# A change to a kernel

A Trainium2 kernel in raw Bass. Each change is traced through the code before it is run; then its result is given, and at the end why.

## The inputs

From the reference program:

~~~python
kernel_name = 'mk_flamingo_gated_d1_seqx_r2_5f55a1'
~~~

The reference program's inputs, by name, type and shape:

~~~text
x: float32 [8, 512, 512]
ctx_1024: float32 [8, 512, 512]
g_xattn: float32 [1]
g_ffn: float32 [1]
L0_xattn_wqg: float32 [512]
L0_xattn_bqg: float32 [512]
L0_xattn_wkg: float32 [512]
L0_xattn_bkg: float32 [512]
L0_xattn_wvg: float32 [512]
L0_xattn_bvg: float32 [512]
L0_xattn_wql: float32 [512]
L0_xattn_bql: float32 [512]
L0_xattn_wkl: float32 [512]
L0_xattn_bkl: float32 [512]
L0_xattn_wvl: float32 [512]
L0_xattn_bvl: float32 [512]
L0_xattn_wp: float32 [512]
L0_xattn_bp: float32 [512]
L0_ffn_w1: float32 [2048, 512]
L0_ffn_b1: float32 [2048]
L0_ffn_w2: float32 [512, 2048]
L0_ffn_b2: float32 [512]
~~~

## The kernel

This version passes the check below. Parts that the changes do not touch are left out, as marked.

~~~python
from contextlib import ExitStack
import concourse.bass as bass
from concourse import mybir
P = 128
F32 = mybir.dt.float32
BF16 = mybir.dt.bfloat16
ALU = mybir.AluOpType
ACT = mybir.ActivationFunctionType
AX = mybir.AxisListType
RMAX = bass.bass_isa.ReduceOp.max
EPS = 1e-5
QP = 127.0
MIN_RANGE = 1e-6
MAGIC = 12582912.0
def gated_xattn_ffn(nc, x, ctx, ctxT, gates, cols, bp, b2, wk, bk_blocks, wk_blocks, bq_rows, w1T, w2T, out):
    B, N, D = x.shape
    HID = w1T.shape[1]
    NH = D // P
    NT = N // P
    KH = HID // P
    T = B * NT
    SCALE = float(D) ** -0.5
    PIECES = 8
    PW = NH * HID // PIECES
    SLOTS = 3
    CH = 4
    CW = KH // CH * N
# ... lines 28 to 34 left out
    w2_v = w2T.rearrange("(q k p) n -> q p k n", p=P, q=PIECES)
    spill = nc.dram_tensor("spilled_hidden", (SPILLED * CH, P, CW), F32, kind="Internal").ap()
    with ExitStack() as es:
        def sb(name, shape, dt):
            return es.enter_context(nc.sbuf_tensor(name, shape, dt))
        def sem(name):
            return es.enter_context(nc.semaphore(name))
        X = sb("X", [P, B, NT, D], F32)
        w1q = sb("w1q", [P, NH * HID], BF16)
        w2q = sb("w2q", [P, KH * D], BF16)
        ring = sb("ring", [P, SLOTS * CH, CW], F32)
        mid = sb("mid", [P, 3072], F32)
        ident = sb("ident", [P, P], F32)
        identb = sb("identb", [P, P], BF16)
        colv = sb("colv", [P, 9 * NH + KH], F32)
        tg = sb("tg", [P, 2], F32)
        st = sb("st", [P, NT, 6], F32)
        ln = sb("ln", [P, 5, NT], F32)
        ve1 = sb("ve1", [P, NT], F32)
        nmean1 = sb("nmean1", [P, NT], F32)
        rstd1 = sb("rstd1", [P, NT], F32)
        nmr1 = sb("nmr1", [P, NT], F32)
        half = sb("half", [P, T], F32)
# ... lines 58 to 63 stand in the diff
        Z = sb("Z", [P, 2 * NH], F32)
        rZ = sb("rZ", [P, 2 * NH], F32)
        rw = sb("rw", [P, 2 * NH], F32)
        sums = sb("sums", [P, T], F32)
        nmean = sb("nmean", [P, T], F32)
        ssq = sb("ssq", [P, T], F32)
        mxd = sb("mxd", [P, T], F32)
        rstd = sb("rstd", [P, T], F32)
        hmax = sb("hmax", [P, B * CH], F32)
        bias1 = sb("bias1", [P, KH], F32)
        sc = sb("sc", [P, 24], F32)
        (W1MAX, W1ALL, SW1, ISW1, W2MAX, W2ALL, SW2, ISW2, XMAX, XALL, XROOT, SX, ISX, S1,
         HMAX, HALL, SH, ISH, S2, PHALF) = (sc[:, i:i + 1] for i in range(20))
        w1max4, w2max4 = hmax[:, 0:4], hmax[:, 4:8]
# ... lines 78 to 85 left out
        q_sb = cut(NT * D).rearrange("p (i h d) -> p i h d", i=NT, h=NH)
        sq_sb = cut(NT * D).rearrange("p (i d) -> p i d", i=NT)
        S_sb = cut(2 * D).rearrange("p (j e) -> p j e", e=P)
        E_sb = cut(2 * D).rearrange("p (j e) -> p j e", e=P)
        dg_sb = cut(2 * D).rearrange("p (j e) -> p j e", e=P)
        M_sb = cut(D).rearrange("p (h e) -> p h e", h=NH)
        L_sb = cut(P)
        ones = cut(P)
        sel = cut(40)
        w_stage = flat[:, 2 * CH * CW:]
        w2f = w2q[:, :].bitcast(F32)
        Tn_sb = w2f[:, 0:1024].rearrange("p (j e) -> p j e", e=P)
        W2o = w2f[:, 1024:2048].rearrange("p (j e) -> p j e", e=P)
        bvb = w2f[:, 2048:3072].rearrange("p (j e) -> p j e", e=P)
        c_sb = w2f[:, 3072:3584]
        Tl_sb = w2f[:, 3584:4096].rearrange("p (h e) -> p h e", h=NH)
        wk_rows = w2f[:, 0:1024].rearrange("p (j e) -> p j e", e=P)
        Rh = mid[:, 0:1024]
        wkm = mid[:, 1024:2048]
        ksum = mid[:, 2048:2560].rearrange("p (h e) -> p h e", h=NH)
        bpt = mid[:, 2560:3072]
        xqT = mid[:, :].bitcast(BF16).rearrange("p (s k n) -> p s k n", s=SLOTS, k=NH)
        b2t = mid[:, 0:512]
        hq = w1q[:, :].rearrange("p (c k n) -> p c k n", c=CH, n=N)
        WQ, BQ, WV, BV = \
            [[colv[:, (4 * g + c) * NH:(4 * g + c + 1) * NH] for g in range(2)] for c in range(4)]
        WP = colv[:, 8 * NH:9 * NH]
# ... lines 113 to 120 stand in the diff
        O_BANK = [5, 6, 7, 5]
        psX = PS[:, 4:6, :].bitcast(BF16).rearrange("p a (k n) -> p (a k) n", n=N)
        cols_in, gates_in, wk_in, bp_in, blocks_in, b2_in = (sem(n) for n in
            ("cols_in", "gates_in", "wk_in", "bp_in", "blocks_in", "b2_in"))
        x_in = [sem(f"x_in{s}") for s in range(2)]
        k_in = [sem(f"k_in{s}") for s in range(2)]
        cT_in = [sem(f"cT_in{s}") for s in range(2)]
        w1_in = sem("w1_in")
        w2_in = sem("w2_in")
        zeroed = sem("zeroed")
        ident_ready = sem("ident_ready")
        consts = sem("consts")
        tanh_ready = sem("tanh_ready")
        setup = sem("setup")
        bn_done, ln_step, ln1_done, pow_done, nmr_done = (sem(n) for n in
            ("bn_done", "ln_step", "ln1_done", "pow_done", "nmr_done"))
        q_done, ks_step, g_done, sk_done, rh_done = (sem(n) for n in
            ("q_done", "ks_step", "g_done", "sk_done", "rh_done"))
        a_step, aT_done, L_done, r_done = (sem(n) for n in ("a_step", "aT_done", "L_done", "r_done"))
        gw_done, s_done, nb_done, exp_done = (sem(n) for n in ("gw_done", "s_done", "nb_done", "exp_done"))
        rz_done, rw_done, dg_done, t_done, tn_done, tl_done = (sem(n) for n in
            ("rz_done", "rw_done", "dg_done", "t_done", "tn_done", "tl_done"))
# ... lines 143 to 148 stand in the diff
        xs_step, xs_pow, scales = (sem(n) for n in ("xs_step", "xs_pow", "scales"))
        y_done, xq_done, xT_done, xqT_done = (sem(n) for n in ("y_done", "xq_done", "xT_done", "xqT_done"))
        h_done, gelu_done, hm_done = (sem(n) for n in ("h_done", "gelu_done", "hm_done"))
        spilled = [sem(f"spilled{s}") for s in range(SLOTS)]
        back_in = [[sem(f"back_in{s}_{c}") for c in range(CH)] for s in range(SLOTS)]
        hs_step, hscale = sem("hs_step"), sem("hscale")
        b2_done, xb_done, hy_done, hq_done = (sem(n) for n in ("b2_done", "xb_done", "hy_done", "hq_done"))
        hq_used = [sem(f"hq_used{c}") for c in range(CH)]
# ... lines 157 to 168 stand in the diff
                    body(SLOTS * j + s, s, j, False)
            for g in range(B // SLOTS * SLOTS, B):
                body(g, g % SLOTS, g // SLOTS, g == B - 1)
        def positions(eng, body):
            with eng.Fori(0, 2) as j:
                for k in range(SLOTS):
                    body(SLOTS * j + k, j * -SPILLED + (SPILLED + k), (SPILLED + k) % SLOTS, j,
                         j if k % 2 == 0 else j * -1 + 1)
            for p in range(2 * SLOTS, B):
                body(p, (p + SPILLED) % B, (p + SPILLED) % SLOTS, p // SLOTS, p % 2)
# ... lines 179 to 208 stand in the diff
                    sp.dma_start(spill[g * CH + c], ring[:, (g % SLOTS) * CH + c, :]).then_inc(spilled[g % SLOTS], 16)
            for p in range(B):
                if p + SLOTS < B:
                    g, s = (p + SLOTS + SPILLED) % B, (p + SPILLED) % SLOTS
                    for c in range(CH):
                        sp.wait_ge(hq_done, CH * p + c + 1)
                        if p == 0 and c == 0:
                            for n in range(SLOTS):
                                sp.wait_ge(spilled[n], 16 * CH * len(range(n, SPILLED, SLOTS)))
                        sp.dma_start(ring[:, s * CH + c, :], spill[g * CH + c]).then_inc(back_in[s][c], 16)
                if p >= 1:
                    g = (p - 1 + SPILLED) % B
                    sp.wait_ge(out_done, NT * (p + 1))
                    sp.dma_start(out_v[g], X[:, g, :, :]).then_inc(stored, 16)
            g = (B - 1 + SPILLED) % B
            for i in range(NT):
                sp.wait_ge(out_done, NT * B + i + 1)
                sp.dma_start(out_v[g, :, i, :], X[:, g, i, :]).then_inc(stored, 16)
            sp.wait_ge(stored, 16 * (B - 1 + NT))
        @block.gpsimd
        def _(pool):
            nc.gpsimd.memset(ident[:, :], 0.0).then_inc(zeroed, 1)
            nc.gpsimd.memset(L_sb[0:40, :], 0.0).then_inc(zeroed, 1)
            nc.gpsimd.memset(Rh[0:40, :], 0.0).then_inc(zeroed, 1)
            nc.gpsimd.memset(sel[:, 0:32], 0.0)
            nc.gpsimd.memset(sel[:, 32:40], 1.0)
            nc.gpsimd.memset(ones, 1.0)
            nc.gpsimd.memset(half[:, :], -0.5)
            nc.gpsimd.memset(PHALF, 0.5)
            for s in range(2):
                nc.gpsimd.memset(k_sb[s][:, :, :, P:HEAD], 1.0).then_inc(consts, 1)
# ... lines 240 to 290 stand in the diff
            pool.wait_ge(mxd_done, B)
            for n, q in enumerate((3, 2, 0, 1)):
                w = w_stage[:, q * CW:(q + 1) * CW]
                nc.gpsimd.tensor_scalar(w, w, ISW2, MAGIC, ALU.mult, ALU.add).then_inc(w2y_done, 1)
                pool.wait_ge(w2y_done, n + 1)
                nc.gpsimd.tensor_scalar(w2q[:, q * CW:(q + 1) * CW], w, -MAGIC, 1.0,
                                        ALU.add, ALU.mult).then_inc(w2q_done, 1)
            pool.wait_ge(hs_step, 1)
            nc.gpsimd.partition_all_reduce(HALL, HMAX, P, RMAX).then_inc(h_all, 1)
            pool.wait_ge(b2_done, 1)
            def position(p, g, s, turn, par):
                xg = X[:, g, :, :]
                nc.gpsimd.tensor_tensor(xg, xg, b2t.rearrange("p (i d) -> p i d", i=1).to_broadcast([P, NT, D]),
                                        ALU.add).then_inc(xb_done, 1)
            positions(pool, position)
        @block.scalar
        def _(act):
            act.dma_start(colv[:, :], cols).then_inc(cols_in, 16)
            act.dma_start(tg[:, :], gates.to_broadcast([P, 2])).then_inc(gates_in, 16)
            act.dma_start(wk_rows.rearrange("p j e -> p (j e)"), wk.to_broadcast([P, 2 * D])).then_inc(wk_in, 16)
            act.dma_start(bpt, bp.to_broadcast([P, D])).then_inc(bp_in, 16)
            act.wait_ge(zeroed, 3)
            act.dma_start(Rh[0:8, :], bk_blocks).then_inc(blocks_in, 16)
            act.dma_start(wkm[32:40, :], wk_blocks).then_inc(blocks_in, 16)
# ... lines 315 to 364 stand in the diff
                act.wait_ge(spilled[s], 16 * CH * turn)
                for h in range(KH):
                    c = h // (KH // CH)
                    if h == 0 and s == 0:
                        act.wait_ge(hm_done, CH * SLOTS * turn)
                    if h == 0 and s > 0:
                        act.wait_ge(hm_done, (turn * SLOTS) * CH)
# ... lines 372 to 374 left out
                    nc.scalar.activation(ring[:, s * CH + c, (h % CH) * N:(h % CH + 1) * N], PS[:, h % 4, :], ACT.Gelu,
                                         scale=S1, bias=bias1[:, h:h + 1]).then_inc(gelu_done, 1)
            groups(act, group)
            act.wait_ge(h_done, KH * B)
            act.dma_start(b2t, b2.to_broadcast([P, D])).then_inc(b2_in, 16)
            act.wait_ge(hscale, 1)
            def position(p, g, s, turn, par):
                for c in range(CH):
                    act.wait_ge(back_in[s][c], 16 * turn)
                    r = ring[:, s * CH + c, :]
                    nc.scalar.activation(r, r, ACT.Copy, scale=ISH, bias=MAGIC).then_inc(hy_done, 1)
            positions(act, position)
        @block.vector
        def _(dve):
# ... lines 389 to 393 left out
            for g in range(2):
                for h in range(NH):
                    j = NH * g + h
                    V.tensor_scalar(W2o[:, j, :], wk_rows[:, j, :], WQ[g][:, h:h + 1], None, ALU.mult)
                    V.tensor_scalar(bvb[:, j, :], ones, BV[g][:, h:h + 1], None, ALU.mult)
                V.tensor_scalar(nbq[:, NH * g:NH * g + NH], BQ[g], float(N), None, ALU.mult)
            dve.wait_ge(tanh_ready, 1)
            for g in range(2):
                V.tensor_scalar(wp2[:, NH * g:NH * g + NH], WP, 2.0, tg[:, 0:1], ALU.mult, ALU.mult)
            dve.wait_ge(bp_in, 16)
            V.tensor_scalar(bpt, bpt, tg[:, 0:1], None, ALU.mult)
            dve.wait_ge(ident_ready, 1)
            V.tensor_copy(identb[:, :], ident[:, :]).then_inc(setup, 1)
            def statistics(b, s):
# ... lines 408 to 414 stand in the diff
                V.tensor_tensor(ln[:, 2], st[:, :, 2], st[:, :, 5], ALU.add).then_inc(ln_step, 1)
                dve.wait_ge(ln_step, 5 * b + 3)
                V.tensor_tensor(ln[:, 3], ln[:, 1], ln[:, 1], ALU.mult).then_inc(ln_step, 1)
                V.tensor_scalar(ln[:, 4], ln[:, 2], 1.0 / D, EPS, ALU.mult, ALU.add).then_inc(ln_step, 1)
                V.tensor_scalar(nmean1[:, :], ln[:, 0], -0.5, None, ALU.mult).then_inc(ln1_done, 1)
                dve.wait_ge(ln_step, 5 * b + 5)
# ... lines 421 to 443 stand in the diff
                for j in range(2 * NH):
                    V.tensor_tensor_reduce(S_sb[:, j, :], S_sb[:, j, :], psR[:, j, :], 1.0, -3.0e38, ALU.add, ALU.max,
                                           mx[:, j:j + 1]).then_inc(s_done, 1)
                dve.wait_ge(s_done, 8 * b + 8)
                V.tensor_scalar(nb[:, :], mx[:, :], -SCALE, None, ALU.mult).then_inc(nb_done, 1)
# ... lines 449 to 509 stand in the diff
                V.tensor_reduce(w2max4[:, k:k + 1], w_stage[:, k * CW:(k + 1) * CW], AX.X, ALU.max,
# ... lines 511 to 522 stand in the diff
                if not (isinstance(g, int) and g == 0):
# ... lines 524 to 530 stand in the diff
                    V.tensor_scalar(yt[:, i, :], X[:, g, i, :],
                                    nmean[:, bass.ds(4 * g + i, 1)], rstd[:, bass.ds(4 * g + i, 1)],
                                    ALU.add, ALU.mult).then_inc(y_done, 1)
                dve.wait_ge(y_done, 4 * g + 4)
                V.tensor_scalar(xq, yt.rearrange("p i d -> p (i d)"), MAGIC, MAGIC, ALU.add,
                                ALU.subtract).then_inc(xq_done, 1)
# ... lines 537 to 539 left out
            def group_max(g, s, c):
                dve.wait_ge(gelu_done, KH * g + (c + 1) * KH // CH)
                V.tensor_reduce(hmax[:, bass.ds(CH * g + c, 1)], ring[:, s * CH + c, :], AX.X, ALU.max,
                                apply_absolute_value=True).then_inc(hm_done, 1)
# ... lines 544 to 548 left out
            V.tensor_reduce(W2MAX, w2max4, AX.X, ALU.max).then_inc(w2_step, 1)
            dve.wait_ge(w2_all, 1)
            V.tensor_scalar(SW2, W2ALL, MIN_RANGE, 1.0 / QP, ALU.max, ALU.mult).then_inc(w2_step, 1)
            dve.wait_ge(w2_step, 6)
            V.reciprocal(ISW2, SW2).then_inc(w2_step, 1)
# ... lines 554 to 563 left out
            dve.wait_ge(hm_done, B * CH)
            V.tensor_reduce(HMAX, hmax[:, :], AX.X, ALU.max).then_inc(hs_step, 1)
            dve.wait_ge(h_all, 1)
            V.tensor_scalar(SH, HALL, MIN_RANGE, 1.0 / QP, ALU.max, ALU.mult).then_inc(hs_step, 1)
            dve.wait_ge(hs_step, 2)
            V.reciprocal(ISH, SH).then_inc(hscale, 1)
            V.scalar_tensor_tensor(S2, SH, SW2, tg[:, 1:2], ALU.mult, ALU.mult).then_inc(hs_step, 1)
            dve.wait_ge(hs_step, 3)
            dve.wait_ge(b2_in, 16)
            V.tensor_scalar(b2t, b2t, S2, None, ALU.mult).then_inc(b2_done, 1)
            def finish(p, g, par):
                dve.wait_ge(xb_done, p + 1)
                dve.wait_ge(hq_used[CH - 1], p + 1)
                for i in range(NT):
                    xi = X[:, g, i, :]
                    V.scalar_tensor_tensor(xi, PS[:, par * NT + i, :], S2, xi,
                                           ALU.mult, ALU.add).then_inc(out_done, 1)
            def chunk(p, s, c):
                dve.wait_ge(hy_done, CH * p + c + 1)
                dve.wait_ge(hq_used[c], p)
                V.tensor_scalar(hq[:, c].rearrange("p k n -> p (k n)"), ring[:, s * CH + c, :], MAGIC, None,
# ... lines 585 to 587 left out
            def position(p, g, s, turn, par):
                chunk(p, s, CH - 1)
                if not (isinstance(p, int) and p == B - 1):
                    for c in range(CH - 1):
                        chunk(p + 1, (s + 1) % SLOTS, c)
                finish(p, g, par)
            positions(dve, position)
        @block.tensor
# ... lines 596 to 655 stand in the diff
                xq = ring[:, s * CH + 2, 0:CW // 2].bitcast(BF16).rearrange("p (i k d) -> p i k d", i=NT, k=NH)
                for k in range(NH):
                    for i in range(NT):
                        mm = nc.tensor.transpose(psX[:, k, i * P:(i + 1) * P], xq[:, i, k, :], identb[:, :])
                mm.then_inc(xT_done, 1)
            w1v = w1q[:, :].rearrange("p (k n) -> p k n", k=NH)
            pe.wait_ge(w1q_done, PIECES)
            transposes(0, 0)
            def group(g, s, turn, last):
                pe.wait_ge(xqT_done, g + 1)
                for h in range(KH):
                    if h == 3 * KH // 4 and not last:
# ... lines 668 to 672 left out
                    for k in range(NH):
                        mm = nc.tensor.matmul(PS[:, h % 4, :], w1v[:, k, h * P:(h + 1) * P], xqT[:, s, k, :],
                                              start=(k == 0), stop=(k == NH - 1))
                    mm.then_inc(h_done, 1)
# ... lines 677 to 679 left out
            pe.wait_ge(gelu_done, KH * B)
            def position(p, g, s, turn, par):
                pe.wait_ge(out_done, NT * p)
                for c in range(CH):
                    pe.wait_ge(hq_done, CH * p + c + 1)
                    for k in range(KH // CH):
                        kk = c * (KH // CH) + k
                        for i in range(NT):
                            mm = nc.tensor.matmul(PS[:, par * NT + i, :],
                                                  hq[:, c, k, i * P:(i + 1) * P], w2v[:, kk, :],
                                                  start=(kk == 0), stop=(kk == KH - 1))
                    mm.then_inc(hq_used[c], 1)
            positions(pe, position)
_OUT = ((8, 512, 512), "float32")
def kernel(**inputs):
# ... lines 695 to 699 left out
    B, N, D = v["x"].shape
    NH = D // P
# ... lines 702 to 734 left out
~~~

## The check

Each version is built for the chip and then run in the instruction-level simulator with its race detector on. The run must end, and the outputs must be finite and agree with the reference within bounds. A version can fail by a data race, a semaphore race, a deadlock, NaN or inf, wrong values, a read of memory that it has not written, or a refusal by the build. The simulator fills memory that was never written with NaN and refuses most reads of bytes that still belong to an earlier tile. The race detector takes semaphore waits and drains, with what follows from them, as order. Queue order serves between TensorE's matmuls and transposes, except in the row-tile case below; on another engine it does not order a compute instruction's write after an earlier compute instruction's read, whatever the distance. It also counts as data races, when nothing orders them, two engines on one PSUM bank and 32-partition quadrant, reads included; two matmuls from different row tiles of one tiling mode into one bank and quadrant; and two Pool instructions in which different Q7 cores both read or both write the same 16 partitions, the cores being counted from each operand's start partition. A wait on an engine's compute instruction covers its earlier compute instructions. Most reads of SBUF or PSUM bytes last written under another tensor's name are refused, padding included.

## Change 1, to the kernel above

~~~diff
--- before.py
+++ after.py
@@ -58,6 +58,7 @@
         acol = sb("acol", [P, 2 * NH], F32)
         nbq = sb("nbq", [P, 2 * NH], F32)
         wp2 = sb("wp2", [P, 2 * NH], F32)
+        pfence = sb("pfence", [P, 1], F32)
         fence = sb("fence", [P, 1], F32)
         mx = sb("mx", [P, 2 * NH], F32)
         nb = sb("nb", [P, 2 * NH], F32)
@@ -113,8 +114,8 @@
         B1 = colv[:, 9 * NH:9 * NH + KH]
         PS = es.enter_context(nc.psum_tensor("PS", [P, 8, 512], F32))
         psG = PS[:, 0:2, 0:2 * HEAD].rearrange("p a (h e) -> p a h e", h=2)
-        psR = PS[:, 2:4, :].rearrange("p a (h e) -> p (a h) e", e=P)
-        psT = psR
+        psR = PS[:, 0:2, :].rearrange("p a (h e) -> p (a h) e", e=P)
+        psT = PS[:, 2:4, :].rearrange("p a (h e) -> p (a h) e", e=P)
         psK = PS[0:40, 4, :]
         psA = PS[0:8, 4, 0:P]
         psC = PS[:, 4, :]
@@ -143,6 +144,7 @@
         m_done, c_done, csb_done, xc_done = (sem(n) for n in ("m_done", "c_done", "csb_done", "xc_done"))
         o_done, x2_done, nm_done, sq_done, mxd_done = (sem(n) for n in
             ("o_done", "x2_done", "nm_done", "sq_done", "mxd_done"))
+        fence_done, ve_done, rstd_done = (sem(n) for n in ("fence_done", "ve_done", "rstd_done"))
         w1_step, w1y_done, w1q_done = (sem(n) for n in ("w1_step", "w1y_done", "w1q_done"))
         w1_all, w2_all, x_all, h_all = (sem(n) for n in ("w1_all", "w2_all", "x_all", "h_all"))
         w2_step, w2y_done, w2q_done = (sem(n) for n in ("w2_step", "w2y_done", "w2q_done"))
@@ -157,12 +159,19 @@
         out_done, stored = sem("out_done"), sem("stored")
         def loads(b, s):
             return (b - s) * 8 + 16
-        def batches(eng, body):
-            body(0, 0, True, False)
-            with eng.Fori(0, (B - 2) // 2) as j:
-                body(2 * j + 1, 1, False, False)
-                body(2 * j + 2, 0, False, False)
-            body(B - 1, 1, False, True)
+        def on(b):
+            return not isinstance(b, int) or 0 <= b < B
+        def wait(eng, semaphore, n):
+            if not isinstance(n, int) or n > 0:
+                eng.wait_ge(semaphore, n)
+        def steps(eng, body):
+            for b in range(-2, 2):
+                body(b, b % 2)
+            with eng.Fori(0, (B - 4) // 2) as j:
+                for s in range(2):
+                    body(2 * j + 2 + s, s)
+            for b in range(B - 2, B + 2):
+                body(b, b % 2)
         def groups(eng, body):
             with eng.Fori(0, B // SLOTS) as j:
                 for s in range(SLOTS):
@@ -179,30 +188,46 @@
         block = es.enter_context(nc.Block())
         @block.sync
         def _(sp):
-            def load(b, s):
+            def load_x(b, s):
+                wait(sp, bn_done, 4 * (b - 1))
                 sp.dma_start(X[:, b, :, :], x_v[b]).then_inc(x_in[s], 16)
+            def load_k(b, s):
+                wait(sp, ks_step, 3 * (b - 1))
+                wait(sp, g_done, b - 1)
                 sp.dma_start(k_sb[s][:, :, :, 0:P],
                              ctx_v[b].rearrange("p i (h e) -> p i h e", h=NH)).then_inc(k_in[s], 16)
+            def load_cT(b, s):
+                wait(sp, o_done, 4 * (b - 1))
                 sp.dma_start(cT_sb[s], ctxT[b]).then_inc(cT_in[s], 16)
-            load(0, 0)
-            load(1, 1)
+            def load_w2(q):
+                sp.wait_ge(w1q_done, q + 1)
+                sp.dma_start(w_stage[:, bass.ds(q * PW, PW)].rearrange("p (k n) -> p k n", n=D),
+                             w2_v[q]).then_inc(w2_in, 16)
+            load_x(0, 0)
+            load_k(0, 0)
+            load_x(1, 1)
+            load_k(1, 1)
+            load_cT(0, 0)
             for k in range(NH):
                 sp.dma_start(w_stage.rearrange("p (k a n) -> p k a n", k=NH, n=PW)[:, k], w1_v[:, k]).then_inc(w1_in, 16)
-            def next_batch(b, s):
-                sp.wait_ge(g_done, b + 1)
-                sp.wait_ge(ks_step, 3 * b + 3)
-                sp.wait_ge(o_done, 4 * b + 4)
-                load(b + 2, s)
-                sp.wait_ge(w1q_done, b + 1)
-                sp.dma_start(w_stage[:, bass.ds(b * PW, PW)].rearrange("p (k n) -> p k n", n=D),
-                             w2_v[b]).then_inc(w2_in, 16)
-            with sp.Fori(0, (B - 2) // 2) as j:
-                next_batch(2 * j, 0)
-                next_batch(2 * j + 1, 1)
+            load_cT(1, 1)
+            load_x(2, 0)
+            load_k(2, 0)
+            load_x(3, 1)
+            def refill(b, s):
+                load_cT(b, s)
+                if on(b + 1):
+                    load_k(b + 1, 1 - s)
+                if on(b + 2):
+                    load_x(b + 2, s)
+                load_w2(b - 2)
+            with sp.Fori(0, (B - 4) // 2) as j:
+                for s in range(2):
+                    refill(2 * j + 2 + s, s)
             for b in range(B - 2, B):
-                sp.wait_ge(w1q_done, b + 1)
-                sp.dma_start(w_stage[:, b * PW:(b + 1) * PW].rearrange("p (k n) -> p k n", n=D),
-                             w2_v[b]).then_inc(w2_in, 16)
+                refill(b, b % 2)
+            for q in range(B - 2, B):
+                load_w2(q)
             for g in range(SPILLED):
                 for c in range(CH):
                     sp.wait_ge(gelu_done, KH * g + (c + 1) * KH // CH)
@@ -240,51 +265,56 @@
             pool.wait_ge(zeroed, 3)
             nc.gpsimd.affine_select(out=ident[:, :], in_=ident[:, :], compare_op=ALU.not_equal, fill=1.0, base=0,
                                     pattern=[[-1, P]], channel_multiplier=1).then_inc(ident_ready, 1)
-            def weights_free(b):
-                pool.wait_ge(t_done, b)
+            def diagonals(b):
+                wait(pool, t_done, b)
                 pool.wait_ge(rw_done, b + 1)
-            def stage1(b, s):
-                pool.wait_ge(ln1_done, b * 2 + 2)
-                pool.wait_ge(q_done, 4 * b)
+                nc.gpsimd.tensor_tensor(pfence[:, :], half[:, 0:1], half[:, 0:1], ALU.add).then_inc(fence_done, 1)
+                for j in range(2 * NH):
+                    nc.gpsimd.tensor_scalar(dg_sb[:, j, :], ident[:, :], rw[:, j:j + 1], 1.0,
+                                            ALU.mult, ALU.mult).then_inc(dg_done, 1)
+            def add_row(b):
+                pool.wait_ge(csb_done, b + 1)
+                nc.gpsimd.tensor_tensor(X[:, b, :, :], X[:, b, :, :],
+                                        c_sb.rearrange("p (i d) -> p i d", i=1).to_broadcast([P, NT, D]),
+                                        ALU.add).then_inc(xc_done, 1)
+            def rstd_x(b):
+                pool.wait_ge(ln1_done, 2 * b + 2)
+                wait(pool, q_done, 4 * b)
+                wait(pool, fence_done, b - 1)
                 nc.gpsimd.tensor_tensor(rstd1[:, :], ve1[:, :], half[:, 0:NT], ALU.pow).then_inc(pow_done, 1)
                 pool.wait_ge(pow_done, b + 1)
-                if not (isinstance(b, int) and b == 0):
-                    weights_free(b - 1)
                 nc.gpsimd.tensor_tensor(nmr1[:, :], nmean1[:, :], rstd1[:, :], ALU.mult).then_inc(nmr_done, 1)
             def key_sum(b, s):
                 pool.wait_ge(k_in[s], loads(b, s))
-                pool.wait_ge(sk_done, b)
+                wait(pool, sk_done, b)
                 k = k_sb[s]
                 nc.gpsimd.tensor_tensor(ksum, k[:, 0, :, 0:P], k[:, 1, :, 0:P], ALU.add).then_inc(ks_step, 1)
                 for i in range(2, NT):
                     pool.wait_ge(ks_step, 3 * b + i - 1)
                     nc.gpsimd.tensor_tensor(ksum, ksum, k[:, i, :, 0:P], ALU.add).then_inc(ks_step, 1)
-            stage1(0, 0)
-            key_sum(0, 0)
-            pool.wait_ge(ident_ready, 1)
-            pool.wait_ge(w1_step, 5)
-            nc.gpsimd.partition_all_reduce(W1ALL, W1MAX, P, RMAX).then_inc(w1_all, 1)
-            def batch(b, s, first, last):
-                if not last:
-                    stage1(b + 1, 1 - s)
-                if last:
-                    weights_free(b)
-                for j in range(2 * NH):
-                    nc.gpsimd.tensor_scalar(dg_sb[:, j, :], ident[:, :], rw[:, j:j + 1], 1.0,
-                                            ALU.mult, ALU.mult).then_inc(dg_done, 1)
-                if not last:
-                    key_sum(b + 1, 1 - s)
-                pool.wait_ge(csb_done, b + 1)
-                nc.gpsimd.tensor_tensor(X[:, b, :, :],
-                                        X[:, b, :, :],
-                                        c_sb.rearrange("p (i d) -> p i d", i=1).to_broadcast([P, NT, D]),
-                                        ALU.add).then_inc(xc_done, 1)
-            batches(pool, batch)
-            pool.wait_ge(xs_step, 4)
+            def rstd_out(b):
+                pool.wait_ge(ve_done, b + 1)
+                nc.gpsimd.tensor_tensor(rstd[:, bass.ds(4 * b, 4)], ssq[:, bass.ds(4 * b, 4)], half[:, 0:4],
+                                        ALU.pow).then_inc(rstd_done, 1)
+            def step(b, s):
+                if on(b):
+                    diagonals(b)
+                if on(b - 1):
+                    add_row(b - 1)
+                if on(b + 2):
+                    rstd_x(b + 2)
+                    key_sum(b + 2, s)
+                if isinstance(b, int) and b == -1:
+                    pool.wait_ge(ident_ready, 1)
+                    pool.wait_ge(w1_step, 5)
+                    nc.gpsimd.partition_all_reduce(W1ALL, W1MAX, P, RMAX).then_inc(w1_all, 1)
+                if on(b - 2):
+                    rstd_out(b - 2)
+            steps(pool, step)
+            pool.wait_ge(xs_step, 3)
             nc.gpsimd.partition_all_reduce(XALL, XMAX, P, RMAX).then_inc(x_all, 1)
             pool.wait_ge(x_all, 1)
             nc.gpsimd.tensor_tensor(XROOT, XALL, PHALF, ALU.pow).then_inc(xs_pow, 1)
-            nc.gpsimd.tensor_tensor(rstd[:, :], ssq[:, :], half[:, :], ALU.pow).then_inc(xs_pow, 1)
             pool.wait_ge(w2_step, 5)
             nc.gpsimd.partition_all_reduce(W2ALL, W2MAX, P, RMAX).then_inc(w2_all, 1)
             pool.wait_ge(w2_step, 7)
@@ -315,50 +345,62 @@
             act.dma_start(L_sb[32:40, :], bq_rows).then_inc(blocks_in, 16)
             act.wait_ge(gates_in, 16)
             nc.scalar.activation(tg[:, :], tg[:, :], ACT.Tanh).then_inc(tanh_ready, 1)
-            def normalise(b, s):
+            def squares(b):
+                wait(act, mxd_done, b)
+                act.wait_ge(nm_done, b + 1)
+                for i in range(NT):
+                    nc.scalar.activation(sq_sb[:, i, :], X[:, b, i, :], ACT.Square,
+                                         bias=nmean[:, bass.ds(4 * b + i, 1)],
+                                         accum_out=ssq[:, bass.ds(4 * b + i, 1)]).then_inc(sq_done, 1)
+            def quantise_w1(q):
+                w = w_stage[:, bass.ds(q * PW, PW)]
+                nc.scalar.activation(w, w, ACT.Copy, scale=ISW1, bias=MAGIC).then_inc(w1y_done, 1)
+                act.wait_ge(w1y_done, q + 1)
+                nc.scalar.activation(w1q[:, bass.ds(q * PW, PW)], w, ACT.Copy, bias=-MAGIC).then_inc(w1q_done, 1)
+            def weights_out(b):
+                wait(act, c_done, b)
+                wait(act, m_done, 4 * b)
+                act.wait_ge(t_done, b + 1)
+                nc.scalar.activation(Tn_sb[:, 0:NH, :], psT[:, 0:NH, :], ACT.Copy).then_inc(tn_done, 1)
+            def local_out(b):
+                for h in range(NH):
+                    nc.scalar.activation(Tl_sb[:, h, :], psT[:, NH + h, :], ACT.Copy,
+                                         scale=WV[1][:, h:h + 1]).then_inc(tl_done, 1)
+                nc.scalar.activation(Tn_sb[:, NH:, :], psT[:, NH:, :], ACT.Copy).then_inc(tn_done, 1)
+            def left_rows(b):
+                act.wait_ge(aT_done, b + 1)
+                wait(act, r_done, b)
+                nc.scalar.activation(L_sb[0:8, :], psA, ACT.Copy).then_inc(L_done, 1)
+            def normalise(b):
                 act.wait_ge(nmr_done, b + 1)
-                act.wait_ge(g_done, b)
+                wait(act, g_done, b)
                 for i in range(NT):
-                    nc.scalar.activation(q_sb[:, i].rearrange("p h d -> p (h d)"),
-                                         X[:, b, i, :], ACT.Identity,
+                    nc.scalar.activation(q_sb[:, i].rearrange("p h d -> p (h d)"), X[:, b, i, :], ACT.Identity,
                                          scale=rstd1[:, i:i + 1], bias=nmr1[:, i:i + 1]).then_inc(q_done, 1)
-            def softmax(b):
-                act.wait_ge(aT_done, b + 1)
-                act.wait_ge(r_done, b)
-                nc.scalar.activation(L_sb[0:8, :], psA, ACT.Copy).then_inc(L_done, 1)
-                act.wait_ge(t_done, b)
+            def exponentials(b):
+                wait(act, t_done, b)
+                wait(act, rz_done, b)
                 act.wait_ge(nb_done, b + 1)
                 for j in range(2 * NH):
                     nc.scalar.activation(E_sb[:, j, :], S_sb[:, j, :], ACT.Exp, scale=SCALE, bias=nb[:, j:j + 1],
                                          accum_out=Z[:, j:j + 1]).then_inc(exp_done, 1)
-            normalise(0, 0)
-            softmax(0)
-            def batch(b, s, first, last):
-                if not last:
-                    normalise(b + 1, 1 - s)
-                act.wait_ge(c_done, b)
-                act.wait_ge(m_done, 4 * b)
-                act.wait_ge(t_done, b + 1)
-                nc.scalar.activation(Tn_sb[:, 0:NH, :], psT[:, 0:NH, :], ACT.Copy).then_inc(tn_done, 1)
-                for h in range(NH):
-                    nc.scalar.activation(Tl_sb[:, h, :], psT[:, NH + h, :], ACT.Copy,
-                                         scale=WV[1][:, h:h + 1]).then_inc(tl_done, 1)
-                nc.scalar.activation(Tn_sb[:, NH:, :], psT[:, NH:, :], ACT.Copy).then_inc(tn_done, 1)
-                if not last:
-                    softmax(b + 1)
-                for i in range(NT):
-                    act.wait_ge(mxd_done, b)
-                    act.wait_ge(nm_done, 4 * b + i + 1)
-                    nc.scalar.activation(sq_sb[:, i, :], X[:, b, i, :], ACT.Square,
-                                         bias=nmean[:, bass.ds(4 * b + i, 1)],
-                                         accum_out=ssq[:, bass.ds(4 * b + i, 1)]).then_inc(sq_done, 1)
-                if first:
-                    act.wait_ge(w1_step, 7)
-                w = w_stage[:, bass.ds(b * PW, PW)]
-                nc.scalar.activation(w, w, ACT.Copy, scale=ISW1, bias=MAGIC).then_inc(w1y_done, 1)
-                act.wait_ge(w1y_done, b + 1)
-                nc.scalar.activation(w1q[:, bass.ds(b * PW, PW)], w, ACT.Copy, bias=-MAGIC).then_inc(w1q_done, 1)
-            batches(act, batch)
+            def step(b, s):
+                if on(b - 2):
+                    squares(b - 2)
+                if on(b):
+                    if isinstance(b, int) and b == 0:
+                        act.wait_ge(w1_step, 7)
+                    quantise_w1(b)
+                    weights_out(b)
+                if on(b + 1):
+                    left_rows(b + 1)
+                if on(b):
+                    local_out(b)
+                if on(b + 2):
+                    normalise(b + 2)
+                if on(b + 1):
+                    exponentials(b + 1)
+            steps(act, step)
             act.wait_ge(t_done, B)
             act.wait_ge(scales, 1)
             def group(g, s, turn, last):
@@ -408,7 +450,7 @@
                 dve.wait_ge(x_in[s], loads(b, s))
                 for i in range(NT):
                     V.bn_stats(st[:, i, :], X[:, b, i, :]).then_inc(bn_done, 1)
-                dve.wait_ge(nmr_done, b)
+                wait(dve, nmr_done, b)
                 dve.wait_ge(bn_done, 4 * b + 4)
                 V.tensor_tensor(ln[:, 0], st[:, :, 1], st[:, :, 4], ALU.add).then_inc(ln_step, 1)
                 V.tensor_tensor(ln[:, 1], st[:, :, 1], st[:, :, 4], ALU.subtract).then_inc(ln_step, 1)
@@ -421,23 +463,26 @@
                 V.scalar_tensor_tensor(ve1[:, :], ln[:, 3], 0.25, ln[:, 4], ALU.mult, ALU.add).then_inc(ln1_done, 1)
             def key_rows(b):
                 dve.wait_ge(sk_done, b + 1)
-                dve.wait_ge(r_done, b)
+                wait(dve, r_done, b)
                 V.tensor_tensor(Rh[32:40, :].rearrange("p (a n) -> p a n", a=2),
                                 PS[32:40, 4:5, :].to_broadcast([8, 2, D]),
                                 wkm[32:40, :].rearrange("p (a n) -> p a n", a=2), ALU.mult).then_inc(rh_done, 1)
-            def scores(b):
+            def columns(b):
                 dve.wait_ge(g_done, b + 1)
+                wait(dve, aT_done, b)
                 for g in range(2):
                     V.tensor_tensor(acol[:, NH * g:NH * g + NH].rearrange("p (a h) -> p a h", a=2), psG[:, :, :, P],
                                     WQ[g].rearrange("p (a h) -> p a h", a=2), ALU.mult).then_inc(a_step, 1)
                 dve.wait_ge(a_step, 3 * b + 2)
                 V.tensor_tensor(acol[:, :], acol[:, :], nbq[:, :], ALU.add).then_inc(a_step, 1)
-                dve.wait_ge(exp_done, 8 * b)
+            def products(b):
+                wait(dve, exp_done, 8 * b)
                 for g in range(2):
                     V.tensor_tensor(S_sb[:, NH * g:NH * g + NH, :].rearrange("p (a h) e -> p a h e", a=2),
                                     psG[:, :, :, 0:P],
                                     W2o[:, NH * g:NH * g + NH, :].rearrange("p (a h) e -> p a h e", a=2),
                                     ALU.mult).then_inc(gw_done, 1)
+            def scores(b):
                 dve.wait_ge(r_done, b + 1)
                 dve.wait_ge(gw_done, 3 * b + 2)
                 V.tensor_copy(fence[:, :], nbq[:, 0:1]).then_inc(gw_done, 1)
@@ -449,61 +494,78 @@
             def largest_square(b):
                 dve.wait_ge(sq_done, 4 * b + 4)
                 V.tensor_reduce(mxd[:, bass.ds(4 * b, 4)], sq_sb, AX.X, ALU.max).then_inc(mxd_done, 1)
-            statistics(0, 0)
-            key_rows(0)
-            scores(0)
-            for k in range(NH):
+                V.tensor_scalar(ssq[:, bass.ds(4 * b, 4)], ssq[:, bass.ds(4 * b, 4)], 1.0 / D, EPS,
+                                ALU.mult, ALU.add).then_inc(ve_done, 1)
+            def w1_max():
                 dve.wait_ge(w1_in, 16 * NH)
-                V.tensor_reduce(w1max4[:, k:k + 1], w_stage[:, k * HID:(k + 1) * HID], AX.X, ALU.max,
-                                apply_absolute_value=True).then_inc(w1_step, 1)
-            dve.wait_ge(w1_step, 4)
-            V.tensor_reduce(W1MAX, w1max4, AX.X, ALU.max).then_inc(w1_step, 1)
-            def batch(b, s, first, last):
+                for k in range(NH):
+                    V.tensor_reduce(w1max4[:, k:k + 1], w_stage[:, k * HID:(k + 1) * HID], AX.X, ALU.max,
+                                    apply_absolute_value=True).then_inc(w1_step, 1)
+                dve.wait_ge(w1_step, 4)
+                V.tensor_reduce(W1MAX, w1max4, AX.X, ALU.max).then_inc(w1_step, 1)
+            def w1_scale():
+                dve.wait_ge(w1_all, 1)
+                V.tensor_scalar(SW1, W1ALL, MIN_RANGE, 1.0 / QP, ALU.max, ALU.mult).then_inc(w1_step, 1)
+                dve.wait_ge(w1_step, 6)
+                V.reciprocal(ISW1, SW1).then_inc(w1_step, 1)
+            def weights(b):
                 dve.wait_ge(exp_done, 8 * b + 8)
                 V.reciprocal(rZ[:, :], Z[:, :]).then_inc(rz_done, 1)
-                dve.wait_ge(dg_done, 8 * b)
+                wait(dve, dg_done, 8 * b)
                 dve.wait_ge(rz_done, b + 1)
                 V.tensor_tensor(rw[:, :], rZ[:, :], wp2[:, :], ALU.mult).then_inc(rw_done, 1)
-                if first:
-                    dve.wait_ge(w1_all, 1)
-                    V.tensor_scalar(SW1, W1ALL, MIN_RANGE, 1.0 / QP, ALU.max, ALU.mult).then_inc(w1_step, 1)
-                    dve.wait_ge(w1_step, 6)
-                    V.reciprocal(ISW1, SW1).then_inc(w1_step, 1)
-                if not last:
-                    statistics(b + 1, 1 - s)
-                if not first:
-                    largest_square(b - 1)
-                if not last:
-                    key_rows(b + 1)
-                dve.wait_ge(o_done, 4 * b)
-                dve.wait_ge(tl_done, 4 * b + 4)
-                for h in range(NH):
-                    V.scalar_tensor_tensor(M_sb[:, h, :], psT[:, h, :], WV[0][:, h:h + 1], Tl_sb[:, h, :],
-                                           ALU.mult, ALU.add).then_inc(m_done, 1)
-                dve.wait_ge(xc_done, b)
+            def add_product(b, tiles):
+                for i in tiles:
+                    dve.wait_ge(xc_done, b + 1)
+                    dve.wait_ge(o_done, 4 * b + i + 1)
+                    V.scalar_tensor_tensor(X[:, b, i, :], PS[:, O_BANK[i], :], 1.0, X[:, b, i, :], ALU.mult, ALU.add,
+                                           accum_out=sums[:, bass.ds(4 * b + i, 1)]).then_inc(x2_done, 1)
+            def means(b):
+                dve.wait_ge(x2_done, 4 * b + 4)
+                V.tensor_scalar(nmean[:, bass.ds(4 * b, 4)], sums[:, bass.ds(4 * b, 4)],
+                                -1.0 / D, None, ALU.mult).then_inc(nm_done, 1)
+            def constant_row(b):
+                wait(dve, xc_done, b)
                 dve.wait_ge(c_done, b + 1)
                 V.tensor_tensor(c_sb, psC, bpt, ALU.add).then_inc(csb_done, 1)
-                if not last:
+            def value_weights(b):
+                wait(dve, o_done, 4 * b)
+                dve.wait_ge(tn_done, 2 * b + 2)
+                for h in range(NH):
+                    V.scalar_tensor_tensor(M_sb[:, h, :], Tn_sb[:, h, :], WV[0][:, h:h + 1], Tl_sb[:, h, :],
+                                           ALU.mult, ALU.add).then_inc(m_done, 1)
+            def step(b, s):
+                if on(b):
+                    weights(b)
+                if on(b + 2):
+                    statistics(b + 2, s)
+                if on(b + 1):
+                    columns(b + 1)
+                    key_rows(b + 1)
+                    products(b + 1)
+                if on(b - 2):
+                    largest_square(b - 2)
+                if on(b + 1):
                     scores(b + 1)
-                for i in range(NT):
-                    dve.wait_ge(xc_done, b + 1)
-                    dve.wait_ge(o_done, 4 * b + i + 1)
-                    xi = X[:, b, i, :]
-                    V.scalar_tensor_tensor(xi, PS[:, O_BANK[i], :], 1.0, xi, ALU.mult, ALU.add,
-                                           accum_out=sums[:, bass.ds(4 * b + i, 1)]).then_inc(x2_done, 1)
-                for i in range(NT):
-                    dve.wait_ge(x2_done, 4 * b + i + 1)
-                    V.tensor_scalar(nmean[:, bass.ds(4 * b + i, 1)], sums[:, bass.ds(4 * b + i, 1)],
-                                    -1.0 / D, None, ALU.mult).then_inc(nm_done, 1)
-            batches(dve, batch)
-            largest_square(B - 1)
-            V.tensor_scalar(ssq[:, :], ssq[:, :], 1.0 / D, EPS, ALU.mult, ALU.add).then_inc(xs_step, 1)
-            dve.wait_ge(xs_step, 1)
+                if on(b - 1):
+                    add_product(b - 1, range(NT - 1))
+                if on(b):
+                    constant_row(b)
+                if on(b - 1):
+                    add_product(b - 1, range(NT - 1, NT))
+                    means(b - 1)
+                if on(b):
+                    value_weights(b)
+                if isinstance(b, int) and b == -1:
+                    w1_max()
+                    w1_scale()
+            steps(dve, step)
+            dve.wait_ge(ve_done, B)
             V.reciprocal(sums[:, :], ssq[:, :]).then_inc(xs_step, 1)
             dve.wait_ge(mxd_done, B)
+            dve.wait_ge(xs_step, 1)
+            V.tensor_tensor(mxd[:, :], mxd[:, :], sums[:, :], ALU.mult).then_inc(xs_step, 1)
             dve.wait_ge(xs_step, 2)
-            V.tensor_tensor(mxd[:, :], mxd[:, :], sums[:, :], ALU.mult).then_inc(xs_step, 1)
-            dve.wait_ge(xs_step, 3)
             V.tensor_reduce(XMAX, mxd[:, :], AX.X, ALU.max).then_inc(xs_step, 1)
             def w2_max(k):
                 dve.wait_ge(w2_in, 16 * PIECES)
@@ -511,12 +573,13 @@
                                 apply_absolute_value=True).then_inc(w2_step, 1)
             w2_max(0)
             w2_max(1)
-            dve.wait_ge(xs_pow, 2)
+            dve.wait_ge(xs_pow, 1)
+            dve.wait_ge(rstd_done, B)
             V.tensor_scalar(SX, XROOT, MIN_RANGE, 1.0 / QP, ALU.max, ALU.mult).then_inc(xs_step, 1)
-            dve.wait_ge(xs_step, 5)
+            dve.wait_ge(xs_step, 4)
             V.reciprocal(ISX, SX).then_inc(xs_step, 1)
             V.tensor_tensor(S1, SX, SW1, ALU.mult).then_inc(xs_step, 1)
-            dve.wait_ge(xs_step, 7)
+            dve.wait_ge(xs_step, 6)
             V.tensor_scalar(rstd[:, :], rstd[:, :], ISX, None, ALU.mult).then_inc(xs_step, 1)
             V.tensor_scalar(bias1[:, :], B1, S1, None, ALU.mult).then_inc(scales, 1)
             def quantise_x(g, s, turn):
@@ -524,7 +587,7 @@
                     dve.wait_ge(spilled[s], 16 * CH * turn)
                 if s == 2:
                     dve.wait_ge(w2q_done, 2)
-                dve.wait_ge(xs_step, 8)
+                dve.wait_ge(xs_step, 7)
                 yt = ring[:, s * CH + 3, :].rearrange("p (i d) -> p i d", i=NT)
                 xq = ring[:, s * CH + 2, 0:CW // 2].bitcast(BF16)
                 for i in range(NT):
@@ -596,60 +659,74 @@
         def _(pe):
             pe.wait_ge(setup, 1)
             pe.wait_ge(blocks_in, 48)
-            def grams(b, s):
-                pe.wait_ge(csb_done, b - 1) if not isinstance(b, int) or b > 0 else None
-                pe.wait_ge(ks_step, 3 * b + 3)
-                nc.tensor.matmul(psK, sel, ksum.rearrange("p h e -> p (h e)"), start=True, stop=True).then_inc(sk_done, 1)
+            def gram(b, s):
                 pe.wait_ge(k_in[s], loads(b, s))
-                pe.wait_ge(gw_done, 3 * b)
+                wait(pe, s_done, 8 * b)
                 pe.wait_ge(q_done, 4 * b + 4)
                 for h in range(NH):
                     for i in range(NT):
                         mm = nc.tensor.matmul(psG[:, h // 2, h % 2, :], q_sb[:, i, h, :], k_sb[s][:, i, h, :],
                                               start=(i == 0), stop=(i == NT - 1))
                 mm.then_inc(g_done, 1)
-            def rank_terms(b):
+            def key_sums(b):
+                wait(pe, csb_done, b - 1)
+                pe.wait_ge(ks_step, 3 * b + 3)
+                nc.tensor.matmul(psK, sel, ksum.rearrange("p h e -> p (h e)"), start=True, stop=True).then_inc(sk_done, 1)
+            def normalised(b):
+                pe.wait_ge(dg_done, 8 * b + 8)
+                wait(pe, tn_done, 2 * b)
+                for j in range(2 * NH):
+                    mm = nc.tensor.matmul(psT[:, j, :], E_sb[:, j, :], dg_sb[:, j, :], start=True, stop=True)
+                mm.then_inc(t_done, 1)
+            def turn_columns(b):
                 pe.wait_ge(rh_done, b + 1)
                 pe.wait_ge(a_step, 3 * b + 3)
                 nc.tensor.transpose(psA, acol[:, :], ident[:, :]).then_inc(aT_done, 1)
+            def rank_terms(b):
                 pe.wait_ge(L_done, b + 1)
-                pe.wait_ge(m_done, 4 * b)
+                pe.wait_ge(gw_done, 3 * b + 2)
                 for g in range(2):
-                    mm = nc.tensor.matmul(PS[:, 2 + g, :], L_sb[0:40, :], Rh[0:40, g * D:(g + 1) * D],
+                    mm = nc.tensor.matmul(PS[:, g, :], L_sb[0:40, :], Rh[0:40, g * D:(g + 1) * D],
                                           start=True, stop=True)
                 mm.then_inc(r_done, 1)
-            grams(0, 0)
-            rank_terms(0)
-            def batch(b, s, first, last):
-                pe.wait_ge(dg_done, 8 * b + 8)
-                for j in range(2 * NH):
-                    mm = nc.tensor.matmul(psT[:, j, :], E_sb[:, j, :], dg_sb[:, j, :], start=True, stop=True)
-                mm.then_inc(t_done, 1)
-                if not last:
-                    grams(b + 1, 1 - s)
+            def constant_row(b):
                 pe.wait_ge(tn_done, 2 * b + 2)
-                if not last:
-                    pe.wait_ge(rh_done, b + 2)
                 for h in range(NH):
                     for g in range(2):
                         mm = nc.tensor.matmul(psC[:, h * P:(h + 1) * P], bvb[:, NH * g + h, :],
                                               Tn_sb[:, NH * g + h, :], start=(g == 0), stop=(g == 1))
                 mm.then_inc(c_done, 1)
-                if not last:
-                    pe.wait_ge(csb_done, b + 1)
-                    rank_terms(b + 1)
+            def value_product(b, s, tiles):
                 pe.wait_ge(cT_in[s], loads(b, s))
                 pe.wait_ge(m_done, 4 * b + 4)
-                for i in range(NT):
+                for i in tiles:
                     if i == 0:
-                        pe.wait_ge(x2_done, 4 * b)
+                        wait(pe, x2_done, 4 * b)
                     if i == 3:
                         pe.wait_ge(x2_done, 4 * b + 1)
                     for h in range(NH):
                         mm = nc.tensor.matmul(PS[:, O_BANK[i], h * P:(h + 1) * P], cT_sb[s][:, h, i, :], M_sb[:, h, :],
                                               start=True, stop=True)
                     mm.then_inc(o_done, 1)
-            batches(pe, batch)
+            def step(b, s):
+                if on(b + 1):
+                    gram(b + 1, 1 - s)
+                    key_sums(b + 1)
+                if on(b):
+                    normalised(b)
+                if on(b + 1):
+                    turn_columns(b + 1)
+                if on(b - 1):
+                    value_product(b - 1, 1 - s, range(1))
+                if on(b + 1):
+                    rank_terms(b + 1)
+                if on(b - 1):
+                    value_product(b - 1, 1 - s, range(1, NT - 1))
+                if on(b):
+                    constant_row(b)
+                if on(b - 1):
+                    value_product(b - 1, 1 - s, range(NT - 1, NT))
+            steps(pe, step)
             def transposes(g, s):
                 pe.wait_ge(xqT_done, g)
                 pe.wait_ge(xq_done, g + 1)
~~~

### Trace

1. Hunks in order.
 - `pfence` [P,1] and the semaphores `fence_done`, `ve_done`, `rstd_done` are added.
 - psR moves to banks 0-1 (those of psG); psT alone keeps banks 2-3.
 - `batches` becomes `steps`, b from -2 to B+1, with guards `on` and `wait`.
 - SP: split loads (x_in, k_in, cT_in, w2_in).
 - Pool: diagonals, add_row, rstd_x, key_sum, rstd_out.
 - ScalarE: squares, quantise_w1, weights_out, left_rows, local_out, normalise, exponentials.
 - VectorE: columns, products, scores, weights, means, value_weights; M now reads Tn_sb instead of psT; xs_step is renumbered.
 - TensorE: gram, key_sums, normalised, turn_columns, rank_terms, constant_row, value_product.

2. Loop ranges with B=8. `steps` gives -2..1, then Fori(0,2) with 2j+2+s = 2..5, then 6..9. In the loop `on` is true for every offset: b+2 ≤ 7 and b-2 ≥ 0. Slot parity holds: b%2 = s for negative b too, since -1%2 = 1. SP: refill 2..5 in the loop and 6, 7 after it; load_k(b+1) reaches 7 and load_x(b+2) reaches 7 at refill(5). load_w2 gets 0..5, then 6, 7. All loads occur once.

3. Semaphore counts of loads. `loads(b, s)` = 8(b-s)+16: b=2 gives 32, matching two loads in slot 0. Can two loads of one slot be in flight together? load_x(2) waits bn_done ≥ 4; statistics(0) incremented those after its x_in wait, so x(0) had landed. load_k(2) waits ks_step ≥ 3 and g_done ≥ 1. load_cT(2) waits o_done ≥ 4. Each closes on a consumer of the previous load in that slot.

4. xs_step count. Increments: reciprocal 1, mult 2, reduce 3; Pool waits 3. SX gives 4, ISX 5, S1 6, then `dve.wait_ge(xs_step, 6)`; rstd gives 7, and quantise_x waits 7. SX waits `xs_pow` 1, now its only increment. Consistent. `rstd_done` ≥ B covers the Pool writes of rstd.

5. Deadlock, first trips. PE at b=-1: gram(0) waits k_in, q_done 4; key_sums(0) waits ks_step 3; turn_columns(0) waits rh_done 1, a_step 3; rank_terms(0) waits L_done 1, gw_done 2.
 - DVE at b=-2: statistics(0). At -1: statistics(1) waits nmr_done 1; then columns(0) waits g_done 1, key_rows(0), products(0), scores(0), w1_max, w1_scale (w1_all).
 - Pool at -2: rstd_x(0), key_sum(0). At -1: rstd_x(1) waits ln1_done 4 and q_done 4; key_sum(1) waits sk_done 1; then the W1 reduce waits w1_step 5.
 - ACT at -2: normalise(0). At -1: left_rows(0) waits aT_done 1, normalise(1) waits nmr_done 2 and g_done 1, exponentials(0) waits nb_done 1.
 All progress. SP: the w1 loads wait for nothing; load_cT(1) is unblocked; load_x(2) waits bn_done 4, load_k(2) waits ks_step 3 and g_done 1, load_x(3) waits bn_done 8. Closes.

6. Trip b=0.
 - DVE: weights(0) (exp_done 8), statistics(2) (nmr_done 2), columns(1) (g_done 2).
 - PE: gram(1) waits s_done 8 and q_done 8; key_sums(1); normalised(0) waits dg_done 8; turn_columns(1); rank_terms(1) waits L_done 2 and gw_done 5; constant_row(0) waits tn_done 2.
 - ACT: quantise_w1(0), weights_out(0) waits t_done 1, left_rows(1) waits aT_done 2, local_out(0), normalise(2) waits nmr_done 3, exponentials(1).
 - Pool: diagonals(0) waits rw_done 1, rstd_x(2) waits ln1_done 6, q_done 8, key_sum(2) waits load_k(2).
 - DVE continues: scores(1) waits r_done 2; constant_row(0) waits c_done 1; value_weights(0) waits tn_done 2.
 PE reaches constant_row(0) after rank_terms(1), and local_out(0) follows left_rows(1), which needs only turn_columns(1). No cycle.

7. Middle trip b=2.
 - PE: gram(3) (s_done 24, q_done 16), key_sums(3) (csb_done 2), normalised(2) (tn_done 4), value_product(1) tile 0 (m_done 8, cT_in), rank_terms(3), tiles 1-2, constant_row(2), tile 3 (x2_done 5).
 - DVE: weights(2), statistics(4), columns(3), key_rows(3), products(3), largest_square(0) (sq_done 4), scores(3), add_product(1) tiles 0-2 (xc_done 2, o_done 5..7), constant_row(2) (c_done 3), tile 3.
 - ACT squares(0) at b=2 waits nm_done 1, from DVE step 1.
 - Pool add_row(1) waits csb_done 2, from DVE step 1; then rstd_x(4) waits ln1_done 10, from statistics(4), and rstd_out(0) waits ve_done 1.
 - SP refill(2): load_cT(2) waits o_done 4, which falls in PE step 1; load_w2(0) waits w1q_done 1; load_x(4) waits bn_done 12.
 Statistics(4) needs load_x(4), which does not depend on DVE step 2. No cycle.

8. PSUM banks 0-1 now carry psG and psR. Does gram(b+1) overwrite psR(b) unread? It waits `s_done, 8 * b` in its own index: 8 per earlier batch; VectorE's reads are complete. Does rank_terms overwrite psG while products reads it? It waits `gw_done, 3 * b + 2`; columns precedes products on VectorE, so a wait on products covers it. Does the fence count interfere? It is the third gw_done increment per batch, incremented after r_done; 3b+2 means both products. Closes.

9. psT in banks 2-3. Readers are weights_out and local_out on ScalarE; normalised(b) waits tn_done 2b, the last reader's count, covering the Tl reads. value_weights no longer touches psT and waits tn_done 2b+2, which covers the preceding tl writes. Bank 4: psK, psA and psC.
 - key_sums(b+1) writes after csb_done b and after c_done in PE order. psA(b) was read by left_rows(b); has it been read before key_sums(b+1)? rank_terms(b), earlier on PE, waited L_done b+1. Closes.
 - turn_columns(b+1) writes bank 4 quadrant 0; key_rows reads quadrant 1, and rh_done is awaited anyway.
 - constant_row(b) writes all quadrants after rank_terms(b+1) waited L_done. Closes.
 - `value_product` bank 5: tile 0 waits x2_done 4b, tile 3 waits x2_done 4b+1. Banks 6, 7 follow x2_done 4b too.

10. Write-after-read in SBUF.
 - dg_sb: diagonals waits t_done b. rw: weights waits `dg_done, 8 * b`. rZ: rewritten by the reciprocal without a wait on rw_done b by name; dg_done 8b is awaited only after the reciprocal. What else orders it? exp_done 8b+8 is awaited first, and exponentials(b) waits t_done b, hence dg_done 8b, hence rw_done b. Closes.
 - Z: exponentials(b) waits rz_done b. E_sb: t_done b. S_sb: exp_done 8b in products. nb: written in scores(b) by nb_done; ordered by exp_done 8b. mx: rewritten in scores(b) after exp_done 8b implies nb_done b.
 - acol: columns waits aT_done b. Rh[32:40]: r_done b. L_sb: r_done b.
 - Tn_sb halves: weights_out waits c_done b and m_done 4b; Tl_sb falls under the same m_done. M_sb: o_done 4b. c_sb: xc_done b.
 - ln, st, ve1, nmean1: statistics writes st by bn_stats before `nmr_done`. Are earlier st reads ordered? x_in(b) follows load_x(b), which waits bn_done 4(b-1), batch b-2 complete, and not the reads in batch b-1's ln steps. However batch b-1's ln_step waits at `5*b+3` and `5*b+5` on VectorE precede in program order and cover all st reads. Closes.
 - nmr1, rstd1: q_done 4b; ve1 read by pow precedes nmr_done. ksum: sk_done b. q_sb: g_done b.

11. pfence: a [P,1] write on Pool, repeatedly written by Pool itself. Two same-engine writes need order: rstd_x(b) waits fence_done b-1. In step b, rstd_x(b+2) waits fence_done b+1, its own diagonals' fence; the next fence follows. For the tail, steps 6 and 7 have no rstd_x: fence(6) writes after rstd_x(7) in step 5 awaited fence_done 6, covering fences 0..5. Then fence(7) follows fence(6) by `t_done, 7` and `rw_done, 8`: t_done 7 means dg_done 56, whose instructions follow fence(6) on Pool, and a wait covers earlier ones. Closes.

12. X rows and sums. add_row(b) writes X in place; are earlier readers bn_stats(b) and normalise(b) done? csb_done implies c_done, tn_done, t_done and g_done, hence q_done. add_product waits xc_done; squares waits nm_done, after x2_done 4b+4. sq_sb is rewritten after mxd_done b. largest_square writes ssq after sq_done; rstd_out reads after ve_done.
 The in-place `V.tensor_scalar(ssq...)` has its accumulators awaited by sq_done 4b+4. `sums` is overwritten by the final reciprocal, after the reads by means: nm_done 8 precedes squares(7), sq_done 32, ve_done 8. Closes.

13. w_stage hazards. load_w2(q) overwrites piece q after w1q_done q+1, which follows w1_max through w1_step 7. w_stage is `flat` from 2*CH*CW; the cut buffers below it are partly unseen, but are unchanged in place. Is Tn_sb in w2f overlapped with wk_rows, written by DMA and read in setup? Tn's first write follows t_done 1, hence rw_done and the setup reads on VectorE.

14. New operands: Tn_sb is fp32 SBUF, legal for VectorE; pfence is SBUF and reads `half`, memset earlier on Pool. The Pool core split matches between memset and read, all at partition 0. The memset of half precedes waits on `zeroed` only; rstd_x read it likewise before, and the ordering there is the remaining small question. The earlier zeroed increments precede half's memset; `consts` does come after it, and in rstd_x(0) ln1_done 2 comes from VectorE. The first-read pattern is unaltered.

15. Drain: step 8 runs add_row(7), value_product(7), squares(6); step 9 squares(7), largest_square(7), rstd_out(7). On PE step 8, value_product(7) waits m_done 32 from step 7. All closes. The forecast is a pass. The riskiest new access is psR written over psG in banks 0-1, closed by `pe.wait_ge(gw_done, 3 * b + 2)`, with gram closed by `wait(pe, s_done, 8 * b)`. Residual doubt lies in same-engine orders among the lines left out.

Verdict before the run: it passes the check (chance of passing: 77 in 100).

### Result

The version passed the check.

## Why change 1 passed

A near version failed with a semaphore race:

~~~text
SemaphoreRace: DVE (I-1425) waits for semaphore $106 x_in0 >= 16, which can be met by SP (I-52) (incremented it to 16) and also by SP (I-62) (incremented it to 32): on hardware the wait may pass after either.
~~~

From that version to this one:

~~~diff
--- before.py
+++ after.py
@@ -190,8 +190,9 @@
         def _(sp):
             def load_x(b, s):
+                wait(sp, bn_done, 4 * (b - 1))
                 sp.dma_start(X[:, b, :, :], x_v[b]).then_inc(x_in[s], 16)
             def load_k(b, s):
+                wait(sp, ks_step, 3 * (b - 1))
                 wait(sp, g_done, b - 1)
-                wait(sp, ks_step, 3 * (b - 1))
                 sp.dma_start(k_sb[s][:, :, :, 0:P],
                              ctx_v[b].rearrange("p i (h e) -> p i h e", h=NH)).then_inc(k_in[s], 16)
@@ -311,5 +312,5 @@
                     rstd_out(b - 2)
             steps(pool, step)
-            pool.wait_ge(xs_step, 4)
+            pool.wait_ge(xs_step, 3)
             nc.gpsimd.partition_all_reduce(XALL, XMAX, P, RMAX).then_inc(x_all, 1)
             pool.wait_ge(x_all, 1)
@@ -560,11 +561,10 @@
                     w1_scale()
             steps(dve, step)
-            V.tensor_scalar(ssq[:, :], ssq[:, :], 1.0 / D, EPS, ALU.mult, ALU.add).then_inc(xs_step, 1)
-            dve.wait_ge(xs_step, 1)
+            dve.wait_ge(ve_done, B)
             V.reciprocal(sums[:, :], ssq[:, :]).then_inc(xs_step, 1)
             dve.wait_ge(mxd_done, B)
+            dve.wait_ge(xs_step, 1)
+            V.tensor_tensor(mxd[:, :], mxd[:, :], sums[:, :], ALU.mult).then_inc(xs_step, 1)
             dve.wait_ge(xs_step, 2)
-            V.tensor_tensor(mxd[:, :], mxd[:, :], sums[:, :], ALU.mult).then_inc(xs_step, 1)
-            dve.wait_ge(xs_step, 3)
             V.tensor_reduce(XMAX, mxd[:, :], AX.X, ALU.max).then_inc(xs_step, 1)
             def w2_max(k):
@@ -577,8 +577,8 @@
             dve.wait_ge(rstd_done, B)
             V.tensor_scalar(SX, XROOT, MIN_RANGE, 1.0 / QP, ALU.max, ALU.mult).then_inc(xs_step, 1)
-            dve.wait_ge(xs_step, 5)
+            dve.wait_ge(xs_step, 4)
             V.reciprocal(ISX, SX).then_inc(xs_step, 1)
             V.tensor_tensor(S1, SX, SW1, ALU.mult).then_inc(xs_step, 1)
-            dve.wait_ge(xs_step, 7)
+            dve.wait_ge(xs_step, 6)
             V.tensor_scalar(rstd[:, :], rstd[:, :], ISX, None, ALU.mult).then_inc(xs_step, 1)
             V.tensor_scalar(bias1[:, :], B1, S1, None, ALU.mult).then_inc(scales, 1)
@@ -588,5 +588,5 @@
                 if s == 2:
                     dve.wait_ge(w2q_done, 2)
-                dve.wait_ge(xs_step, 8)
+                dve.wait_ge(xs_step, 7)
                 yt = ring[:, s * CH + 3, :].rearrange("p (i d) -> p i d", i=NT)
                 xq = ring[:, s * CH + 2, 0:CW // 2].bitcast(BF16)
~~~

The place most easily broken is the split load of X. A separate `load_x` no longer stands behind the waits on g_done, ks_step and o_done that the old combined `next_batch` had before `load(b + 2, s)`. Each slot's loads share one semaphore, `x_in[s]`.

`wait(sp, bn_done, 4 * (b - 1))` keeps it right. load_x(2, 0) waits for bn_done 4. Those increments come from the `bn_stats` of batch 0, which VectorE issues only after `dve.wait_ge(x_in[s], loads(b, s))` has passed at 16. The next increment of that semaphore therefore cannot meet the earlier wait.

The near version had no wait in `load_x`. Its message says DVE (I-1425), waiting for x_in0 >= 16, could be met by SP (I-52), which raises it to 16, and by SP (I-62), which raises it to 32. These are likely load_x(0, 0) and load_x(2, 0). The rule comes from the message, and the Trainium skill on DMA gives the hazard behind it: two DMAs in flight on one semaphore can fill each other's count before the first has landed. In the kernel before the change, the g_done wait did the job, because it follows q_done and hence the statistics of that batch.

On a chip. No chip run of this version is shown, and a pass in the simulator leaves that open.

The trace in hindsight. The forecast was right. Step 3 decided it: it asks whether two loads of one slot can be in flight together, and closes with bn_done ≥ 4 for load_x(2), which is exactly the line the near version lacks. Step 15 names psR over psG as the riskiest access instead; the waits it quotes do close that. Step 14 leaves the order of the `half` memset before its first read open, and step 13 rests partly on left-out buffer lines; the pass settles both for the simulator only.

To carry over. When a combined DMA load is split and issued earlier, and its consumer waits for only part of the total that the loads add to one semaphore, check for each load that its issuer waits on an instruction which itself follows the consumer's wait on the previous load of the same semaphore, or waits for that previous load's own increments.
